# A change to a kernel

A Trainium2 kernel in Tile for eight cores. Each change is traced through the code before it is run; then its result is given, and at the end why.

## The inputs

From the reference program:

~~~python
kernel_name = 'mk_adj_resnorm_d4_adj_r2_275dcd'
~~~

The reference program's inputs, by name, type and shape, before any split over the cores:

~~~text
x: bfloat16 [2048, 256]
adj: bfloat16 [2048, 2048]
L0_gnn_weight: bfloat16 [256, 256]
L0_gnn_bias: bfloat16 [256]
L0_gnn_node_w: bfloat16 [256, 1]
L0_gnn_edge_w: bfloat16 [256, 256]
L1_gnn_W_sa: bfloat16 [256, 256]
L1_gnn_a_sa: bfloat16 [1, 512]
L1_gnn_W_gcnb: bfloat16 [256, 256]
L1_gnn_b_gcnb: bfloat16 [256]
L1_gnn_Wa: bfloat16 [1, 512]
L1_gnn_ba: bfloat16 [1]
L1_gnn_Wb: bfloat16 [1, 512]
L1_gnn_bb: bfloat16 [1]
L2_gnn_weight: bfloat16 [256, 256]
L3_gnn_W1: bfloat16 [256, 512]
L3_gnn_b1: bfloat16 [512]
L3_gnn_W2: bfloat16 [512, 512]
L3_gnn_b2: bfloat16 [512]
L3_gnn_W3: bfloat16 [512, 256]
L3_gnn_b3: bfloat16 [256]
~~~

## The kernel

This version passes the check below. Lines that stand in the diff are not repeated here, as marked.

~~~python
import concourse.bass as bass
from concourse import mybir
from concourse.masks import make_identity
BF = mybir.dt.bfloat16
F32 = mybir.dt.float32
ACT = mybir.ActivationFunctionType
OP = mybir.AluOpType
AX = mybir.AxisListType
GROUPS = [list(range(8))]
# ... lines 10 to 16 stand in the diff
def _body(tc, ins, outs):
    nc = tc.nc
# ... lines 19 to 25 stand in the diff
            return sb.tile(shape, dt, name=name, tag=SHARE.get(name, name))
        def PS(dt=F32):
            return pp.tile([128, 512 if dt == F32 else 1024], dt, name="ps", tag="ps")
        junkp = pj.tile([128, 512], F32, name="junkp")
        warmt = T([128, 512], BF, "warmt")
        V.memset(warmt[:], 0.0)
        ident = T([128, 128], BF, "ident")
        make_identity(nc, ident[:])
        identf = T([128, 128], F32, "identf")
        make_identity(nc, identf[:])
        onesf = T([128, 128], F32, "onesf")
        V.memset(onesf[:], 1.0)
        onesb = T([128, 128], BF, "onesb")
        V.memset(onesb[:], 1.0)
        mhalf = T([128, 1], F32, "mhalf")
# ... lines 41 to 89 stand in the diff
        def warm(n, rhs=None, cols=256):
            for _ in range(n):
                PE.matmul(junkp[:, 0:cols], lhsT=onesb[:], rhs=(warmt[:, 0:cols] if rhs is None else rhs), start=True, stop=True)
        def copy_s(out, in_):
            S.copy(out=out, in_=in_)
        def copy_v(out, in_):
            V.tensor_copy(out=out, in_=in_)
        def tr4(src):
            p = PS(BF)
            for k in range(2):
                for t in range(2):
                    PE.transpose(p[:, k * 256 + t * 128:k * 256 + (t + 1) * 128], src(t)[:, k * 128:(k + 1) * 128], ident[:])
# ... lines 102 to 285 stand in the diff
            V.tensor_scalar(out=out, in0=z, scalar1=mv[:, i, 0:1], scalar2=scale if scale is not None else rstd[:, i:i + 1], op0=OP.subtract, op1=OP.mult)
        def evac2(ps2, out):
            copy_v(out[0], ps2[0])
            copy_s(out[1], ps2[1])
        class Exchange:
            def __init__(self, outs):
                self.outs = outs
# ... lines 293 to 329 stand in the diff
        for k in range(2):
            PE.matmul(p[:, 0:256], lhsT=vlB[:, k, :], rhs=x1T[:, k, :], start=k == 0, stop=k == 1)
        slB = T([128, 256], F32, "slB")
# ... lines 333 to 349 stand in the diff
                PE.matmul(pr[:, t:t + 1], lhsT=AT[:, j % 2, j // 2, t * 128:(t + 1) * 128], rhs=onesb[:, 0:1], start=j == 0, stop=j == 15)
        warm(12)
        e1v = [e[:].bitcast(BF) for e in e1]
        sr99 = T([128, 2, 8], F32, "sr99")
        sr01 = T([128, 2, 8], F32, "sr01")
        E1T = T([128, 2, 8, 256], BF, "E1T")
        pT = [PS(), PS()]
        for t in range(2):
            for dk in range(2):
                for r in range(8):
                    PE.matmul(pT[dk][:, 0:256], lhsT=e1v[t][:, r, dk * 128:(dk + 1) * 128], rhs=AT[:, t, r, :], start=t == 0 and r == 0, stop=t == 1 and r == 7)
        def e_tile(t, r):
            tt = rot.tile([128, 256], F32, name="tt")
            V.scalar_tensor_tensor(out=tt[:], in0=slB[:], scalar=sr99[:, t, r:r + 1], in1=in1[:, t, r, :], op0=OP.add, op1=OP.max)
            S.activation(out=E1T[:, t, r, :], in_=tt[:], func=ACT.Exp, bias=sr01[:, t, r:r + 1], scale=-1.0)
        UT = T([128, 2, 2, 256], BF, "UT")
        at = T([128, 2, 2], F32, "at")
        wb = T([128, 2, 256], F32, "wb")
        for t in range(2):
            V.tensor_scalar(out=sr99[:, t, :], in0=e1[t][:, :, 128], scalar1=0.99, scalar2=None, op0=OP.mult)
            V.tensor_scalar(out=sr01[:, t, :], in0=e1[t][:, :, 128], scalar1=-0.01, scalar2=None, op0=OP.mult)
            for r in range(8):
                e_tile(t, r)
                if t == 0 and r in (3, 5):
                    in1_chunk(1, (r - 3) // 2)
                if t == 1 and r == 2:
                    evac2([q[:, 0:256] for q in pT], [UT[:, 1, 0, :], UT[:, 1, 1, :]])
        pU = [PS(), PS()]
        pb = [PS(), PS()]
        pl = PS()
        def u_mm(t, r):
            for dk in range(2):
                PE.matmul(pU[dk][:, 0:256], lhsT=e1v[t][:, r, dk * 128:(dk + 1) * 128], rhs=E1T[:, t, r, :], start=t == 0 and r == 0, stop=t == 1 and r == 7)
        for r in range(8):
            u_mm(0, r)
        for r in range(3):
            u_mm(1, r)
        for t in range(2):
            for k in range(2):
                PE.matmul(pl[:, 2 * t:2 * t + 2], lhsT=x1T[:, k, t * 128:(t + 1) * 128], rhs=wab[:, 2 + k, :], start=k == 0, stop=False)
                PE.matmul(pl[:, 2 * t:2 * t + 2], lhsT=UT[:, 1, k, t * 128:(t + 1) * 128], rhs=wab[:, k, :], start=False, stop=False)
            PE.matmul(pl[:, 2 * t:2 * t + 2], lhsT=onesb[0:1, :], rhs=bab[:], start=False, stop=True)
        for t in range(2):
            for k in range(2):
                PE.matmul(pb[t][:, 0:256], lhsT=UT[:, 1, k, t * 128:(t + 1) * 128], rhs=Wgb[:, k, :], start=k == 0, stop=False)
            PE.matmul(pb[t][:, 0:256], lhsT=onesb[0:1, :], rhs=bgb[:], start=False, stop=True)
        for r in range(3, 8):
            u_mm(1, r)
        ps1 = PS()
        for t in range(2):
            for j in range(16):
                PE.matmul(ps1[:, t:t + 1], lhsT=E1T[:, j // 8, j % 8, t * 128:(t + 1) * 128], rhs=onesb[:, 0:1], start=j == 0, stop=j == 15)
        S.activation(out=at[:].rearrange("p t c -> p (t c)"), in_=pl[:, 0:4], func=ACT.Exp, scale=-1.0)
        V.tensor_scalar(out=at[:], in0=at[:], scalar1=1.0, scalar2=None, op0=OP.add)
        V.reciprocal(out=at[:], in_=at[:])
        S.preload_act_table_set("exp_and_others")
        for t in range(2):
            S.activation(out=wb[:, t, :], in_=pb[t][:, 0:256], func=ACT.Copy, scale=at[:, t, 1:2])
        rsum = T([128, 2], F32, "rsum")
        dinv = T([128, 2], F32, "dinv")
        dnz = T([128, 2], F32, "dnz")
        V.tensor_scalar(out=rsum[:], in0=pr[:, 0:2], scalar1=1.0, scalar2=None, op0=OP.add)
        V.tensor_scalar(out=dnz[:], in0=rsum[:], scalar1=0.0, scalar2=None, op0=OP.not_equal)
        V.tensor_scalar(out=dinv[:], in0=dnz[:], scalar1=-1.0, scalar2=1.0, op0=OP.mult, op1=OP.add)
        V.tensor_tensor(out=rsum[:], in0=rsum[:], in1=dinv[:], op=OP.add)
        G.tensor_tensor(out=dinv[:], in0=rsum[:], in1=mhalf[:].broadcast_to([128, 2]), op=OP.pow)
        V.tensor_tensor(out=dinv[:], in0=dinv[:], in1=dnz[:], op=OP.mult)
        e2 = [T([128, 8, 256], BF, f"e2{t}") for t in range(2)]
        ex = Exchange(e2)
        evac2([q[:, 0:256] for q in pU], [UT[:, 0, 0, :], UT[:, 0, 1, :]])
        r1 = T([128, 2], F32, "r1")
        V.tensor_scalar(out=r1[:], in0=ps1[:, 0:2], scalar1=1e-5, scalar2=None, op0=OP.add)
        V.reciprocal(out=r1[:], in_=r1[:])
        V.tensor_tensor(out=r1[:], in0=r1[:], in1=at[:, :, 0], op=OP.mult)
        z1 = T([128, 2, 256], F32, "z1")
        m2 = T([128, 2, 256], BF, "m2")
        y2 = T([128, 2, 256], BF, "y2")
        rd = T([128, 2], F32, "rd")
        pa = [PS(), PS()]
        for t in range(2):
            for k in range(2):
                PE.matmul(pa[t][:, 0:256], lhsT=UT[:, 0, k, t * 128:(t + 1) * 128], rhs=Wsa[:, k, :], start=k == 0, stop=k == 1)
        diagd = T([128, 2, 128], BF, "diagd")
        dg = T([128, 2, 128], F32, "dg")
        dB = T([128, 256], BF, "dB")
        warm(12)
        for t in range(2):
            w = junk[:, t, :]
            V.scalar_tensor_tensor(out=w, in0=pa[t][:, 0:256], scalar=r1[:, t:t + 1], in1=wb[:, t, :], op0=OP.mult, op1=OP.add)
            S.activation(out=w, in_=w, func=ACT.Tanh, scale=0.5)
        for t in range(2):
            V.scalar_tensor_tensor(out=z1[:, t, :], in0=m1[t][:, 0:256], scalar=2.0, in1=junk[:, t, :], op0=OP.mult, op1=OP.add)
            stats_pool(2 + t, z1[:, t, :], 4e-5)
            V.tensor_scalar(out=dg[:, t, :], in0=identf[:], scalar1=dinv[:, t:t + 1], scalar2=None, op0=OP.mult)
            V.tensor_scalar(out=diagd[:, t, :], in0=ident[:], scalar1=dinv[:, t:t + 1], scalar2=None, op0=OP.mult)
            V.tensor_tensor(out=rd[:, t:t + 1], in0=rstd[:, 2 + t:3 + t], in1=dinv[:, t:t + 1], op=OP.mult)
            normalize(2 + t, z1[:, t, :], y2[:, t, :], rd[:, t:t + 1])
            ex.send(y2[:, t, :])
        S.preload_act_table_set("natural_log_exp_and_others")
        p = PS()
        PE.matmul(p[:, 0:256], lhsT=onesf[:], rhs=dg[:].rearrange("p t i -> p (t i)"), start=True, stop=True)
        copy_v(dB[:], p[:, 0:256])
        ATd = T([128, 2, 8, 256], BF, "ATd")
        for t in range(2):
            for h in range(2):
                V.tensor_tensor(out=ATd[:, t, 4 * h:4 * h + 4, :], in0=AT[:, t, 4 * h:4 * h + 4, :], in1=dB[:].unsqueeze(1).broadcast_to([128, 4, 256]), op=OP.mult)
        for t in range(2):
            normalize(2 + t, z1[:, t, :], m2[:, t, :])
        b12f = T([128, 2, 4], F32, "b12f")
        V.tensor_copy(out=b12f[:], in_=b12[:])
        def agg(e, d0, at_, q, t, start, stop):
            for r in range(8):
                PE.matmul(q[:, 0:256], lhsT=e[t][:, r, d0:d0 + 128], rhs=at_[:, t, r, :], start=start and r == 0, stop=stop and r == 7, skip_group_check=True)
        pu = [PS(), PS()]
        for dk in range(2):
            for t in range(2):
                PE.matmul(pu[dk][:, t * 128:(t + 1) * 128], lhsT=y2[:, t, dk * 128:(dk + 1) * 128], rhs=diagd[:, t, :], start=t == 0, stop=False, skip_group_check=True)
        warm(12)
        for t in range(2):
            for dk in range(2):
                agg(e2, dk * 128, ATd, pu[dk], t, False, t == 1)
        e3 = [T([128, 8, 256], BF, f"e3{t}") for t in range(2)]
        ex = Exchange(e3)
        U2 = T([128, 2, 256], BF, "U2")
        evac2([q[:, 0:256] for q in pu], [U2[:, 0, :], U2[:, 1, :]])
        z2 = T([128, 2, 256], F32, "z2")
        m3 = T([128, 2, 256], BF, "m3")
        ps = [PS(), PS()]
        for t in range(2):
# ... lines 479 to 488 stand in the diff
            if t == 1:
                normalize(4, z2[:, 0, :], m3[:, 0, :])
                ex.send(m3[:, 0, :])
        normalize(5, z2[:, 1, :], m3[:, 1, :])
        ex.send(m3[:, 1, :])
        warm(14, m3[:, 0, :])
        pu = [PS(), PS()]
        for t in range(2):
            for dk in range(2):
                agg(e3, dk * 128, AT, pu[dk], t, t == 0, t == 1)
        e4 = [T([128, 8, 256], BF, f"e4{n}") for n in range(4)]
        ex = Exchange(e4)
        U3 = T([128, 2, 256], BF, "U3")
        evac2([q[:, 0:256] for q in pu], [U3[:, 0, :], U3[:, 1, :]])
        h1 = T([128, 4, 256], BF, "h1")
        def relu_bias(h, out, p, l):
            if h % 2:
                S.activation(out=out, in_=p, func=ACT.Relu, bias=b12f[:, l, h:h + 1], scale=1.0)
            else:
                V.tensor_scalar(out=out, in0=p, scalar1=b12f[:, l, h:h + 1], scalar2=0.0, op0=OP.add, op1=OP.max)
        for h in range(4):
            p = PS()
            for k in range(2):
                PE.matmul(p[:, 0:256], lhsT=W31[:, k, h * 128:(h + 1) * 128], rhs=U3[:, k, :], start=k == 0, stop=k == 1)
            relu_bias(h, h1[:, h, :], p[:, 0:256], 0)
        g4 = T([128, 4, 256], BF, "g4")
        for ch in range(2):
            for t in range(2):
                p = PS()
                for k in range(4):
                    PE.matmul(p[:, 0:256], lhsT=h1[:, k, t * 128:(t + 1) * 128], rhs=W32[:, k, ch * 256:(ch + 1) * 256], start=k == 0, stop=k == 3)
                n = ch * 2 + t
                (copy_v if t == 0 else copy_s)(g4[:, n, :], p[:, 0:256])
                ex.send(g4[:, n, :])
        warm(8)
        h2 = T([128, 4, 256], BF, "h2")
        ph = [PS() for _ in range(4)]
        for ch in range(2):
            for t in range(2):
                for dk in range(2):
                    agg(e4[2 * ch:2 * ch + 2], dk * 128, AT, ph[2 * ch + dk], t, t == 0, t == 1)
            for dk in range(2):
                relu_bias(2 * ch + dk, h2[:, 2 * ch + dk, :], ph[2 * ch + dk][:, 0:256], 1)
        e5 = [T([128, 8, 256], BF, f"e5{t}") for t in range(2)]
        ex = Exchange(e5)
        y5 = T([128, 2, 256], BF, "y5")
        for t in range(2):
            p = PS()
            for k in range(4):
                PE.matmul(p[:, 0:256], lhsT=h2[:, k, t * 128:(t + 1) * 128], rhs=W33[:, k, :], start=k == 0, stop=k == 3)
            evac2([p[:, 0:128], p[:, 128:256]], [y5[:, t, 0:128], y5[:, t, 128:256]])
            ex.send(y5[:, t, :])
        warm(14)
        e6 = [T([128, 8, 256], BF, f"e6{t}") for t in range(2)]
        z4 = T([128, 2, 256], F32, "z4")
        o4 = T([128, 2, 256], BF, "o4")
        ov = outs[0].rearrange("(r t p) f -> p t r f", r=8, t=2)
        ex = Exchange(e6)
        for t in range(2):
            p = PS()
            PE.matmul(p[:, 0:256], lhsT=onesb[0:1, :], rhs=b3r[:], start=True, stop=False)
            for u in range(2):
                for r in range(8):
                    PE.matmul(p[:, 0:256], lhsT=AT[:, u, r, t * 128:(t + 1) * 128], rhs=e5[u][:, r, :], start=False, stop=u == 1 and r == 7)
            V.tensor_tensor(out=z4[:, t, :], in0=p[:, 0:256], in1=m3[:, t, :], op=OP.add)
            stats(6 + t, z4[:, t, :])
            normalize(6 + t, z4[:, t, :], o4[:, t, :])
            ex.send(o4[:, t, :])
            nc.sync.dma_start(out=ov[:, t], in_=e6[t][:])
~~~

## The check

Each version is built for the chip and then run in the instruction-level simulator with its race detector on. The run must end, and the outputs must be finite and agree with the reference within bounds. A version can fail by a data race, a semaphore race, a deadlock, NaN or inf, wrong values, a read of memory that it has not written, or a refusal by the build. The simulator fills memory that was never written with NaN and refuses most reads of bytes that still belong to an earlier tile. Tile gives a tile its slot at its first write; tiles of one tag take their slots in the order in which the code first writes them, while other ready work may be reordered; a deadlock over slots is found when the kernel is built.

## Change 1, to the kernel above

~~~diff
--- before.py
+++ after.py
@@ -10,7 +10,7 @@
 POS = 9000000000000000.0
 BIG = 1e30
 def input_shard_spec():
-    return {"adj": (("core_a", "core_b", "hbm"), None)}
+    return {"adj": (("core_a", "core_b", "hbm"), None), "x": (("core_a", "core_b", "hbm"), None)}
 def kernel(tc, ins, outs):
     with tc.manual_schedule():
         _body(tc, ins, outs)
@@ -19,7 +19,7 @@
     PE, V, S, G = nc.tensor, nc.vector, nc.scalar, nc.gpsimd
     x = ins["x"]
     adj = ins["adj"]
-    SHARE = {"P": "b8b", "in1": "b8b", "mneg": "b8c", "e20": "b8c", "xT": "b8a", "e30": "b8a"}
+    SHARE = {"P": "b8b", "in1": "b8b", "mneg": "b8c", "e20": "b8c"}
     with tc.sbuf_pool(name="sb", bufs=1) as sb, tc.sbuf_pool(name="rot", bufs=4) as rot, \
             tc.psum_pool(name="pj", bufs=1) as pj, tc.psum_pool(name="pp", bufs=7) as pp:
         def T(shape, dt, name):
@@ -41,49 +41,51 @@
         V.memset(mhalf[:], -0.5)
         epsc = T([128, 1], F32, "epsc")
         V.memset(epsc[:], 1e-5)
-        pid = nc.sync.partition_id()
         E0 = T([128, 2, 256], BF, "E0")
-        xall = T([128, 16, 256], BF, "xall")
         xo = T([128, 2, 256], BF, "xo")
         A = T([128, 2, 2048], BF, "A")
-        xv = x[:, :].rearrange("(j p) d -> p j d", p=128)
+        W0x = T([128, 2, 257], BF, "W0x")
+        W0 = W0x[:, :, 0:256]
         av = adj[:, :].rearrange("(t p) j -> p t j", p=128)
+        nc.sync.dma_start(out=xo[:], in_=x[:, :].rearrange("(t p) d -> p t d", p=128))
         nc.scalar.dma_start(out=E0[:], in_=ins["L0_gnn_edge_w"][:, :].rearrange("(k p) d -> p k d", p=128))
-        nc.sync.dma_start(out=xo[:], in_=x[bass.ds(pid * 256, 256), :].rearrange("(t p) d -> p t d", p=128))
-        for c in range(4):
-            q = nc.scalar if c == 0 else nc.sync
-            q.dma_start(out=xall[:, 4 * c:4 * c + 4, :], in_=xv[:, 4 * c:4 * c + 4, :])
-            q.dma_start(out=A[:, :, c * 512:(c + 1) * 512], in_=av[:, :, c * 512:(c + 1) * 512])
+        for h in range(2):
+            for t in range(2):
+                nc.sync.dma_start(out=A[:, t, h * 1024:(h + 1) * 1024], in_=av[:, t, h * 1024:(h + 1) * 1024])
         S.preload_act_table_set("natural_log_exp_and_others")
-        def loadw(name, k, n, q=None):
+        def loadw(name, k, n):
             w = T([128, k, n], BF, name)
-            (q or nc.sync).dma_start(out=w[:], in_=ins[name][:, :].rearrange("(k p) d -> p k d", p=128))
+            nc.sync.dma_start(out=w[:], in_=ins[name][:, :].rearrange("(k p) d -> p k d", p=128))
             return w
         def loadrow(name, n, parts):
             w = T([parts, n], BF, name + "_row")
             nc.sync.dma_start(out=w[:], in_=ins[name][:].unsqueeze(0).broadcast_to([parts, n]) if parts > 1 else ins[name][:].unsqueeze(0))
             return w
+        def loadcol(out, vec):
+            nc.sync.dma_start(out=out, in_=vec.rearrange("(k p) -> p k", p=128))
         nw = T([128, 2], BF, "nw")
         b12 = T([128, 2, 4], BF, "b12")
         asa = T([128, 4], BF, "asa")
+        bc = T([128, 2], BF, "bc")
         wab = T([128, 4, 2], BF, "wab")
         bab = T([1, 2], BF, "bab")
         with nc.allow_non_contiguous_dma(reason="small"):
-            nc.sync.dma_start(out=nw[:], in_=ins["L0_gnn_node_w"][:, 0].rearrange("(k p) -> p k", p=128))
-            W0 = loadw("L0_gnn_weight", 2, 256)
+            nc.sync.dma_start(out=W0, in_=ins["L0_gnn_weight"][:, :].rearrange("(k p) d -> p k d", p=128))
             Wsa = loadw("L1_gnn_W_sa", 2, 256)
-            nc.sync.dma_start(out=asa[:], in_=ins["L1_gnn_a_sa"][0, :].rearrange("(k p) -> p k", p=128))
+            loadcol(asa[:], ins["L1_gnn_a_sa"][0, :])
+            loadcol(nw[:], ins["L0_gnn_node_w"][:, 0])
             biasB = loadrow("L0_gnn_bias", 256, 128)
+            loadcol(bc[:], ins["L0_gnn_bias"][:])
             Wgb = loadw("L1_gnn_W_gcnb", 2, 256)
-            nc.sync.dma_start(out=wab[:, :, 0], in_=ins["L1_gnn_Wa"][0, :].rearrange("(k p) -> p k", p=128))
-            nc.sync.dma_start(out=wab[:, :, 1], in_=ins["L1_gnn_Wb"][0, :].rearrange("(k p) -> p k", p=128))
+            loadcol(wab[:, :, 0], ins["L1_gnn_Wa"][0, :])
+            loadcol(wab[:, :, 1], ins["L1_gnn_Wb"][0, :])
             nc.sync.dma_start(out=bab[:, 0:1], in_=ins["L1_gnn_ba"][:].unsqueeze(0))
             nc.sync.dma_start(out=bab[:, 1:2], in_=ins["L1_gnn_bb"][:].unsqueeze(0))
             bgb = loadrow("L1_gnn_b_gcnb", 256, 1)
             W2 = loadw("L2_gnn_weight", 2, 256)
             W31 = loadw("L3_gnn_W1", 2, 512)
-            nc.sync.dma_start(out=b12[:, 0, :], in_=ins["L3_gnn_b1"][:].rearrange("(k p) -> p k", p=128))
-            nc.sync.dma_start(out=b12[:, 1, :], in_=ins["L3_gnn_b2"][:].rearrange("(k p) -> p k", p=128))
+            loadcol(b12[:, 0, :], ins["L3_gnn_b1"][:])
+            loadcol(b12[:, 1, :], ins["L3_gnn_b2"][:])
             W32 = loadw("L3_gnn_W2", 4, 512)
             W33 = loadw("L3_gnn_W3", 4, 256)
             b3r = loadrow("L3_gnn_b3", 256, 1)
@@ -102,184 +104,18 @@
             return p[:, 0:512]
         def flat(t):
             return t[:].rearrange("p k i -> p (k i)")
-        warm(4, cols=512)
-        ET = T([128, 2, 256], BF, "ET")
-        copy_v(flat(ET), tr4(lambda t: E0[:, t, :]))
-        Mhi = T([128, 2, 256], BF, "Mhi")
-        Mlo = T([128, 2, 256], BF, "Mlo")
-        pm = PS()
-        for dk in range(2):
-            for k in range(2):
-                PE.matmul(pm[:, dk * 256:(dk + 1) * 256], lhsT=ET[:, k, dk * 128:(dk + 1) * 128], rhs=ET[:, k, :], start=k == 0, stop=k == 1)
-        copy_s(flat(Mhi), pm[:])
-        xT = T([128, 2, 2048], BF, "xT")
-        mneg = T([128, 2, 2048], BF, "mneg")
-        AT = T([128, 2, 8, 256], BF, "AT")
-        P = T([128, 2, 2048], BF, "P")
-        PT = T([128, 2, 8, 256], BF, "PT")
-        mn = T([128, 2, 4], F32, "mn")
-        gmn = T([128, 2], F32, "gmn")
-        sm = T([128, 2, 4], F32, "sm")
-        fc = T([128, 2, 4], F32, "fc")
-        def xT_chunk(c, copy):
-            p = PS(BF)
-            for k in range(2):
-                for q in range(4):
-                    PE.transpose(p[:, k * 512 + q * 128:k * 512 + (q + 1) * 128], xall[:, 4 * c + q, k * 128:(k + 1) * 128], ident[:])
-            copy(xT[:, :, c * 512:(c + 1) * 512], p[:].rearrange("p (k j) -> p k j", k=2))
-        def mask_chunk(c):
-            V.tensor_scalar(out=mneg[:, :, c * 512:(c + 1) * 512], in0=A[:, :, c * 512:(c + 1) * 512], scalar1=0.0, scalar2=POS, op0=OP.is_le, op1=OP.mult)
-        def tr_chunk(src, c):
-            p = PS(BF)
-            for q in range(4):
-                o = (q % 2) * 512 + (q // 2) * 256
-                for t in range(2):
-                    PE.transpose(p[:, o + t * 128:o + (t + 1) * 128], src[:, t, (4 * c + q) * 128:(4 * c + q + 1) * 128], ident[:])
-            return p[:].rearrange("p (t r i) -> p t r i", t=2, r=2)
-        def AT_chunk(c, copy):
-            p = tr_chunk(A, c)
-            for t in range(2):
-                copy(AT[:, t, 2 * c:2 * c + 2, :], p[:, t])
-        def scores_mm(c):
-            ps = []
-            for t in range(2):
-                p = PS()
-                for k in range(2):
-                    PE.matmul(p[:], lhsT=g[:, k, t * 128:(t + 1) * 128], rhs=xT[:, k, c * 512:(c + 1) * 512], start=k == 0, stop=k == 1)
-                ps.append(p)
-            return ps
-        def scores_min(c, ps):
-            for t in range(2):
-                em = rot.tile([128, 512], F32, name="em")
-                V.tensor_tensor_reduce(out=em[:], in0=ps[t][:], in1=mneg[:, t, c * 512:(c + 1) * 512], scale=1.0, scalar=3e38,
-                                       op0=OP.add, op1=OP.min, accum_out=mn[:, t, c:c + 1])
-                if c == 3:
-                    V.tensor_reduce(out=gmn[:, t:t + 1], in_=mn[:, t, :], axis=AX.X, op=OP.min)
-                b = mn[:, t, c:c + 1] if c < 3 else gmn[:, t:t + 1]
-                S.activation(out=P[:, t, c * 512:(c + 1) * 512], in_=em[:], func=ACT.Exp, bias=b, scale=-1.0, accum_out=sm[:, t, c:c + 1])
-        xT_chunk(0, copy_v)
-        V.tensor_tensor(out=flat(Mlo), in0=pm[:], in1=flat(Mhi), op=OP.subtract)
-        xoT = T([128, 2, 256], BF, "xoT")
-        copy_v(flat(xoT), tr4(lambda t: xo[:, t, :]))
-        g = T([128, 2, 256], BF, "g")
-        p = PS()
-        for dk in range(2):
-            n = 0
-            for m in (Mhi, Mlo):
-                for k in range(2):
-                    PE.matmul(p[:, dk * 256:(dk + 1) * 256], lhsT=m[:, k, dk * 128:(dk + 1) * 128], rhs=xoT[:, k, :], start=n == 0, stop=n == 3)
-                    n += 1
-        V.tensor_scalar(out=flat(g), in0=p[:], scalar1=-1.0, scalar2=None, op0=OP.mult)
-        mask_chunk(0)
-        xT_chunk(1, copy_s)
-        s0 = scores_mm(0)
-        AT_chunk(0, copy_s)
-        scores_min(0, s0)
-        mask_chunk(1)
-        s1 = scores_mm(1)
-        xT_chunk(2, copy_v)
-        AT_chunk(1, copy_s)
-        scores_min(1, s1)
-        mask_chunk(2)
-        s2 = scores_mm(2)
-        xT_chunk(3, copy_v)
-        scores_min(2, s2)
-        mask_chunk(3)
-        s3 = scores_mm(3)
-        lp = PS()
-        for j in range(16):
-            for k in range(2):
-                PE.matmul(lp[:, j:j + 1], lhsT=xT[:, k, j * 128:(j + 1) * 128], rhs=nw[:, k:k + 1], start=k == 0, stop=k == 1)
-        for t in range(2):
-            for k in range(2):
-                PE.matmul(lp[:, 16 + t:17 + t], lhsT=xoT[:, k, t * 128:(t + 1) * 128], rhs=nw[:, k:k + 1], start=k == 0, stop=k == 1)
-        scores_min(3, s3)
-        for t in range(2):
-            S.activation(out=fc[:, t, :], in_=mn[:, t, :], func=ACT.Exp, bias=gmn[:, t:t + 1], scale=-1.0)
-        AT_chunk(3, copy_v)
-        AT_chunk(2, copy_s)
-        def scale_chunk(c):
-            for t in range(2):
-                V.tensor_scalar(out=P[:, t, c * 512:(c + 1) * 512], in0=P[:, t, c * 512:(c + 1) * 512], scalar1=fc[:, t, c:c + 1], scalar2=None, op0=OP.mult)
-        rs0 = T([128, 2], F32, "rs0")
-        lg = T([128, 18], F32, "lg")
-        lm = T([128, 1], F32, "lm")
-        gm = T([1, 1], F32, "gm")
-        ngm = T([128, 1], F32, "ngm")
-        le = T([128, 18], F32, "le")
-        ls = T([128, 1], F32, "ls")
-        sc0 = T([128, 2], F32, "sc0")
-        pu = [PS(), PS()]
-        scale_chunk(0)
-        def pt_chunk(c):
-            p = tr_chunk(P, c)
-            for t in range(2):
-                V.tensor_tensor(out=PT[:, t, 2 * c:2 * c + 2, :], in0=p[:, t], in1=AT[:, t, 2 * c:2 * c + 2, :], op=OP.mult)
-        def agg0(c, first, last):
-            for q in range(4):
-                for dk in range(2):
-                    j = 4 * c + q
-                    PE.matmul(pu[dk][:, 0:256], lhsT=xall[:, j, dk * 128:(dk + 1) * 128], rhs=PT[:, j % 2, j // 2, :], start=first and q == 0, stop=last and q == 3)
-        pt_chunk(3)
-        scale_chunk(1)
-        pt_chunk(0)
-        agg0(3, True, False)
-        scale_chunk(2)
-        pt_chunk(1)
-        agg0(0, False, False)
-        pt_chunk(2)
-        V.tensor_copy(out=lg[:], in_=lp[:, 0:18])
-        V.tensor_reduce(out=lm[:], in_=lg[:, 0:16], axis=AX.X, op=OP.max)
-        p = PS()
-        PE.transpose(p[0:1, 0:128], lm[:], identf[:])
-        agg0(1, False, False)
-        V.tensor_reduce(out=gm[:], in_=p[0:1, 0:128], axis=AX.X, op=OP.max, negate=True)
-        p = PS()
-        PE.matmul(p[:, 0:1], lhsT=onesf[0:1, :], rhs=gm[:], start=True, stop=True)
-        V.tensor_copy(out=ngm[:], in_=p[:, 0:1])
-        S.activation(out=le[:, 0:16], in_=lg[:, 0:16], func=ACT.Exp, bias=ngm[:], scale=1.0, accum_out=ls[:])
-        S.activation(out=le[:, 16:18], in_=lg[:, 16:18], func=ACT.Exp, bias=ngm[:], scale=1.0)
-        agg0(2, False, True)
-        p = PS()
-        PE.matmul(p[:, 0:1], lhsT=onesf[:], rhs=ls[:], start=True, stop=True)
-        V.memset(fc[:, :, 3:4], 1.0)
-        V.tensor_tensor(out=sm[:], in0=sm[:], in1=fc[:], op=OP.mult)
-        V.tensor_reduce(out=rs0[:], in_=sm[:], axis=AX.X, op=OP.add)
-        V.tensor_scalar(out=sc0[:], in0=rs0[:], scalar1=p[:, 0:1], scalar2=None, op0=OP.mult)
-        V.reciprocal(out=sc0[:], in_=sc0[:])
-        V.tensor_tensor(out=sc0[:], in0=sc0[:], in1=le[:, 16:18], op=OP.mult)
-        xb = T([128, 2, 256], F32, "xb")
-        for t in range(2):
-            V.tensor_tensor(out=xb[:, t, :], in0=xo[:, t, :], in1=biasB[:], op=OP.add)
-        WsaT = T([128, 2, 256], BF, "WsaT")
-        copy_s(flat(WsaT), tr4(lambda t: Wsa[:, t, :]))
-        arb = T([128, 2, 128], BF, "arb")
-        for k in range(2):
-            V.tensor_copy(out=arb[:, k, :], in_=asa[:, 2 + k:3 + k].broadcast_to([128, 128]))
-        p = PS()
-        for k in range(2):
-            PE.matmul(p[:, 0:256], lhsT=arb[:, k, :], rhs=WsaT[:, k, :], start=k == 0, stop=k == 1)
-        vrB = T([128, 256], F32, "vrB")
-        vst = T([128, 6], F32, "vst")
-        vmv = T([128, 2], F32, "vmv")
-        V.bn_stats(out=vst[:], in_=p[:, 0:256])
-        V.bn_aggr(out=vmv[:], in_=vst[:])
-        V.tensor_scalar(out=vrB[:], in0=p[:, 0:256], scalar1=vmv[:, 0:1], scalar2=None, op0=OP.subtract)
-        pv = PS()
-        for dk in range(2):
-            for k in range(2):
-                PE.matmul(pv[:, dk:dk + 1], lhsT=WsaT[:, k, dk * 128:(dk + 1) * 128], rhs=asa[:, k:k + 1], start=k == 0, stop=k == 1)
         st = T([128, 16, 6], F32, "st")
         mv = T([128, 16, 2], F32, "mv")
         rstd = T([128, 16], F32, "rstd")
-        def stats(i, z):
+        def moments(i, z):
             V.bn_stats(out=st[:, i, :], in_=z)
             V.bn_aggr(out=mv[:, i, :], in_=st[:, i, :])
+        def stats(i, z):
+            moments(i, z)
             S.activation(out=rstd[:, i:i + 1], in_=mv[:, i, 1:2], func=ACT.Ln, bias=epsc[:], scale=1.0)
             S.activation(out=rstd[:, i:i + 1], in_=rstd[:, i:i + 1], func=ACT.Exp, scale=-0.5)
         def stats_pool(i, z, eps):
-            V.bn_stats(out=st[:, i, :], in_=z)
-            V.bn_aggr(out=mv[:, i, :], in_=st[:, i, :])
+            moments(i, z)
             V.tensor_scalar(out=mv[:, i, 1:2], in0=mv[:, i, 1:2], scalar1=eps, scalar2=None, op0=OP.add)
             G.tensor_tensor(out=rstd[:, i:i + 1], in0=mv[:, i, 1:2], in1=mhalf[:, 0:1], op=OP.pow)
         def normalize(i, z, out, scale=None):
@@ -293,37 +129,241 @@
                 self.cm = tc.collective(replica_groups=GROUPS, shared_outs=[o[:] for o in outs], sems=len(outs))
                 self.cc = self.cm.__enter__()
                 self.n = 0
-            def send(self, src):
+            def send(self, src, pat="p f", opat=None):
                 o, sem = self.outs[self.n], self.cc.sems[self.n]
-                inc = self.cc.remote_dma_broadcast_einops(o[:], src, remote_sem=sem, repeat="R p f -> S p R f")
+                inc = self.cc.remote_dma_broadcast_einops(o[:], src, remote_sem=sem, repeat=f"R {pat} -> S p R {pat[2:]}")
                 self.cc.wait_inc(sem, inc, acquire=[o[:]])
                 self.n += 1
                 if self.n == len(self.outs):
                     self.cm.__exit__(None, None, None)
+        warm(4, cols=512)
+        xTg = [T([128, 8, 256], BF, f"xTg{u}") for u in range(2)]
+        Sg = T([128, 8, 514], BF, "Sg")
+        ex = Exchange([xTg[0], xTg[1], Sg])
+        xoT = T([128, 2, 2, 128], BF, "xoT")
+        p = PS(BF)
+        for u in range(2):
+            for k in range(2):
+                PE.transpose(p[:, u * 256 + k * 128:u * 256 + (k + 1) * 128], xo[:, u, k * 128:(k + 1) * 128], ident[:])
+        copy_v(xoT[:, 0].rearrange("p k i -> p (k i)"), p[:, 0:256])
+        copy_s(xoT[:, 1].rearrange("p k i -> p (k i)"), p[:, 256:512])
+        for u in range(2):
+            ex.send(xoT[:, u].rearrange("p k i -> p (k i)"))
+        ET = T([128, 2, 256], BF, "ET")
+        copy_v(flat(ET), tr4(lambda t: E0[:, t, :]))
+        Mhi = T([128, 2, 256], BF, "Mhi")
+        Mlo = T([128, 2, 256], BF, "Mlo")
+        pm = [PS(), PS()]
+        for dk in range(2):
+            for k in range(2):
+                PE.matmul(pm[dk][:, 0:256], lhsT=ET[:, k, dk * 128:(dk + 1) * 128], rhs=ET[:, k, :], start=k == 0, stop=k == 1)
+            copy_s(Mhi[:, dk, :], pm[dk][:, 0:256])
+        for dk in range(2):
+            V.tensor_tensor(out=Mlo[:, dk, :], in0=pm[dk][:, 0:256], in1=Mhi[:, dk, :], op=OP.subtract)
+        mneg = T([128, 4, 2, 512], BF, "mneg")
+        AT = T([128, 2, 8, 256], BF, "AT")
+        P = T([128, 2, 4, 512], BF, "P")
+        PT = T([128, 2, 8, 256], BF, "PT")
+        mn = T([128, 2, 4], F32, "mn")
+        gmn = T([128, 2], F32, "gmn")
+        sm = T([128, 2, 4], F32, "sm")
+        fc = T([128, 2, 4], F32, "fc")
+        fb = T([128, 2, 4], BF, "fb")
+        Av = A[:].rearrange("p t (r u q) -> p t r u q", u=2, q=128)
+        def mask_chunk(c):
+            u, h = c // 2, c % 2
+            for t in range(2):
+                V.tensor_scalar(out=mneg[:, c, t, :].rearrange("p (r q) -> p r q", q=128), in0=Av[:, t, 4 * h:4 * h + 4, u, :], scalar1=0.0, scalar2=POS, op0=OP.is_le, op1=OP.mult)
+        def AT_chunk(c, copy):
+            u, h = c // 2, c % 2
+            p = PS(BF)
+            for q in range(4):
+                for t in range(2):
+                    PE.transpose(p[:, q * 256 + t * 128:q * 256 + (t + 1) * 128], Av[:, t, 4 * h + q, u, :], ident[:])
+            copy(AT[:, u, 4 * h:4 * h + 4, :].rearrange("p r i -> p (r i)"), p[:])
+        def scores_mm(c):
+            u, h = c // 2, c % 2
+            ps = []
+            for t in range(2):
+                p = PS()
+                for k in range(2):
+                    PE.matmul(p[:], lhsT=g[:, k, t * 128:(t + 1) * 128], rhs=xTg[u][:, 4 * h:4 * h + 4, k * 128:(k + 1) * 128], start=k == 0, stop=k == 1)
+                ps.append(p)
+            return ps
+        def scores_min(c, ps):
+            for t in range(2):
+                em = rot.tile([128, 512], F32, name="em")
+                V.tensor_tensor_reduce(out=em[:], in0=ps[t][:], in1=mneg[:, c, t, :], scale=1.0, scalar=3e38,
+                                       op0=OP.add, op1=OP.min, accum_out=mn[:, t, c:c + 1])
+                if c == 3:
+                    V.tensor_reduce(out=gmn[:, t:t + 1], in_=mn[:, t, :], axis=AX.X, op=OP.min)
+                    S.activation(out=fc[:, t, :], in_=mn[:, t, :], func=ACT.Exp, bias=gmn[:, t:t + 1], scale=-1.0)
+                b = mn[:, t, c:c + 1] if c < 3 else gmn[:, t:t + 1]
+                S.activation(out=P[:, t, c, :], in_=em[:], func=ACT.Exp, bias=b, scale=-1.0, accum_out=sm[:, t, c:c + 1])
+        AT_chunk(0, copy_v)
+        g = T([128, 2, 256], BF, "g")
+        pg = [PS(), PS()]
+        for dk in range(2):
+            n = 0
+            for m in (Mhi, Mlo):
+                for k in range(2):
+                    PE.matmul(pg[dk][:, 0:256], lhsT=m[:, k, dk * 128:(dk + 1) * 128], rhs=xoT[:, :, k, :], start=n == 0, stop=n == 3)
+                    n += 1
+        mask_chunk(0)
+        V.tensor_scalar(out=g[:, 0, :], in0=pg[0][:, 0:256], scalar1=-1.0, scalar2=None, op0=OP.mult)
+        S.activation(out=g[:, 1, :], in_=pg[1][:, 0:256], func=ACT.Copy, scale=-1.0)
+        AT_chunk(1, copy_s)
+        s0 = scores_mm(0)
+        scores_min(0, s0)
+        s1 = scores_mm(1)
+        mask_chunk(1)
+        scores_min(1, s1)
+        WsaT = T([128, 2, 256], BF, "WsaT")
+        W0T = T([128, 2, 256], BF, "W0T")
+        copy_v(flat(WsaT), tr4(lambda t: Wsa[:, t, :]))
+        copy_v(flat(W0T), tr4(lambda t: W0x[:, t, 0:256]))
+        asv = asa[:].rearrange("p (s k) -> p s k", s=2)
+        psm = pj.tile([128, 64], F32, name="psm")
+        for dk in range(2):
+            for k in range(2):
+                PE.matmul(psm[:, 2 * dk:2 * dk + 2], lhsT=WsaT[:, k, dk * 128:(dk + 1) * 128], rhs=asv[:, :, k], start=k == 0, stop=k == 1)
+        pvl = psm[:, 0:4].rearrange("p (k s) -> p k s", s=2)
+        pvs = T([128, 2, 2], F32, "pvs")
+        vrc = T([128, 2], BF, "vrc")
+        vr0 = T([128, 2], BF, "vr0")
+        V.tensor_copy(out=pvs[:], in_=pvl)
+        V.tensor_copy(out=vr0[:], in_=pvs[:, :, 1])
+        s2 = scores_mm(2)
+        for k in range(2):
+            PE.matmul(psm[:, 4:5], lhsT=onesb[:], rhs=vr0[:, k:k + 1], start=k == 0, stop=k == 1)
+        AT_chunk(2, copy_s)
+        mask_chunk(2)
+        V.scalar_tensor_tensor(out=vrc[:], in0=psm[:, 4:5].broadcast_to([128, 2]), scalar=-1.0 / 256, in1=pvs[:, :, 1], op0=OP.mult, op1=OP.add)
+        scores_min(2, s2)
+        s3 = scores_mm(3)
+        for dk in range(2):
+            for k in range(2):
+                PE.matmul(psm[:, 6 + dk:7 + dk], lhsT=W0T[:, k, dk * 128:(dk + 1) * 128], rhs=vrc[:, k:k + 1], start=k == 0, stop=k == 1)
+        copy_s(W0x[:, :, 256], psm[:, 6:8])
+        mask_chunk(3)
+        So = T([128, 2, 257], BF, "So")
+        pS = [PS(), PS()]
+        for t in range(2):
+            for k in range(2):
+                PE.matmul(pS[t][:, 0:257], lhsT=xoT[:, t, k, :], rhs=W0x[:, k, :], start=k == 0, stop=k == 1)
+        copy_s(So[:, 0, :], pS[0][:, 0:257])
+        copy_s(So[:, 1, :], pS[1][:, 0:257])
+        ex.send(So[:].rearrange("p t f -> p (t f)"))
+        AT_chunk(3, copy_v)
+        scores_min(3, s3)
+        lp = psm[:, 16:34]
+        for j in range(16):
+            for k in range(2):
+                PE.matmul(lp[:, j:j + 1], lhsT=xTg[j // 8][:, j % 8, k * 128:(k + 1) * 128], rhs=nw[:, k:k + 1], start=k == 0, stop=k == 1)
+        for t in range(2):
+            for k in range(2):
+                PE.matmul(lp[:, 16 + t:17 + t], lhsT=xoT[:, t, k, :], rhs=nw[:, k:k + 1], start=k == 0, stop=k == 1)
+        bcB = T([128, 2, 128], BF, "bcB")
+        xb = T([128, 2, 256], F32, "xb")
+        for k in range(2):
+            G.tensor_copy(out=bcB[:, k, :], in_=bc[:, k:k + 1].broadcast_to([128, 128]))
+        for t in range(2):
+            G.tensor_tensor(out=xb[:, t, :], in0=xo[:, t, :], in1=biasB[:], op=OP.add)
+        for t in range(2):
+            for k in range(2):
+                PE.matmul(psm[:, 8 + t:9 + t], lhsT=xoT[:, t, k, :], rhs=vrc[:, k:k + 1], start=k == 0, stop=False)
+            for k in range(2):
+                PE.matmul(psm[:, 8 + t:9 + t], lhsT=bcB[:, k, :], rhs=vrc[:, k:k + 1], start=False, stop=k == 1)
+        lg = T([128, 18], F32, "lg")
+        xbv = T([128, 2], F32, "xbv")
+        lm = T([128, 1], F32, "lm")
+        gm = T([1, 1], F32, "gm")
+        ngm = T([128, 1], F32, "ngm")
+        le = T([128, 18], F32, "le")
+        ls = T([128, 1], F32, "ls")
+        rs0 = T([128, 2], F32, "rs0")
+        sc0 = T([128, 2], F32, "sc0")
+        dgf = T([128, 2, 3, 128], BF, "dgf")
+        V.tensor_copy(out=fb[:], in_=fc[:])
+        V.tensor_copy(out=fc[:], in_=fb[:])
+        for c in range(3):
+            for t in range(2):
+                V.tensor_scalar(out=dgf[:, t, c, :], in0=ident[:], scalar1=fc[:, t, c:c + 1], scalar2=None, op0=OP.mult)
+        V.tensor_copy(out=lg[:], in_=lp)
+        V.tensor_copy(out=xbv[:], in_=psm[:, 8:10])
+        V.tensor_reduce(out=lm[:], in_=lg[:, 0:16], axis=AX.X, op=OP.max)
+        pz = [PS(), PS()]
+        def pt_chunk(c):
+            u, h = c // 2, c % 2
+            p = PS(BF)
+            for q in range(4):
+                for t in range(2):
+                    o, s = p[:, q * 256 + t * 128:q * 256 + (t + 1) * 128], P[:, t, c, q * 128:(q + 1) * 128]
+                    if c < 3:
+                        PE.matmul(o, lhsT=s, rhs=dgf[:, t, c, :], start=True, stop=True)
+                    else:
+                        PE.transpose(o, s, ident[:])
+            for n in range(2):
+                V.tensor_tensor(out=PT[:, u, 4 * h + 2 * n:4 * h + 2 * n + 2, :].rearrange("p r i -> p (r i)"), in0=p[:, n * 512:(n + 1) * 512],
+                                in1=AT[:, u, 4 * h + 2 * n:4 * h + 2 * n + 2, :].rearrange("p r i -> p (r i)"), op=OP.mult)
+        def agg0(c, first, last):
+            u, h = c // 2, c % 2
+            for q in range(4):
+                for t in range(2):
+                    r = 4 * h + q
+                    PE.matmul(pz[t][:, 0:257], lhsT=PT[:, u, r, t * 128:(t + 1) * 128], rhs=Sg[:, r, u * 257:(u + 1) * 257], start=first and q == 0, stop=last and q == 3)
+        pt_chunk(0)
+        pt_chunk(1)
+        p = PS()
+        PE.transpose(p[0:1, 0:128], lm[:], identf[:])
+        agg0(0, True, False)
+        pt_chunk(2)
+        V.tensor_reduce(out=gm[:], in_=p[0:1, 0:128], axis=AX.X, op=OP.max, negate=True)
+        agg0(1, False, False)
+        p = PS()
+        PE.matmul(p[:, 0:1], lhsT=onesf[0:1, :], rhs=gm[:], start=True, stop=True)
+        pt_chunk(3)
+        V.tensor_copy(out=ngm[:], in_=p[:, 0:1])
+        S.activation(out=le[:, 0:16], in_=lg[:, 0:16], func=ACT.Exp, bias=ngm[:], scale=1.0, accum_out=ls[:])
+        S.activation(out=le[:, 16:18], in_=lg[:, 16:18], func=ACT.Exp, bias=ngm[:], scale=1.0)
+        V.memset(fc[:, :, 3:4], 1.0)
+        V.tensor_tensor(out=sm[:], in0=sm[:], in1=fc[:], op=OP.mult)
+        V.tensor_reduce(out=rs0[:], in_=sm[:], axis=AX.X, op=OP.add)
+        agg0(2, False, False)
+        p = PS()
+        PE.matmul(p[:, 0:1], lhsT=onesf[:], rhs=ls[:], start=True, stop=True)
+        agg0(3, False, True)
+        V.tensor_scalar(out=sc0[:], in0=rs0[:], scalar1=p[:, 0:1], scalar2=None, op0=OP.mult)
+        V.reciprocal(out=sc0[:], in_=sc0[:])
+        V.tensor_tensor(out=sc0[:], in0=sc0[:], in1=le[:, 16:18], op=OP.mult)
+        bigT = T([128, 2, 8, 256], BF, "bigT")
+        def big_chunk(t, h):
+            V.tensor_scalar(out=bigT[:, t, 4 * h:4 * h + 4, :], in0=AT[:, t, 4 * h:4 * h + 4, :], scalar1=0.0, scalar2=BIG, op0=OP.is_equal, op1=OP.mult)
+        for t in range(2):
+            for h in range(2):
+                big_chunk(t, h)
         e1 = [T([128, 8, 129], F32, f"e1{t}") for t in range(2)]
         ex = Exchange(e1)
-        U = T([128, 2, 256], BF, "U0")
-        evac2([q[:, 0:256] for q in pu], [U[:, 0, :], U[:, 1, :]])
         z = T([128, 2, 256], F32, "z0")
         m1f = [T([128, 129], F32, f"m1{t}") for t in range(2)]
         m1 = [m[:].bitcast(BF) for m in m1f]
         junk = T([128, 2, 256], F32, "junk")
         dot = T([128, 2], F32, "dot")
-        ps = [PS(), PS()]
-        for t in range(2):
-            for k in range(2):
-                PE.matmul(ps[t][:, 0:256], lhsT=U[:, k, t * 128:(t + 1) * 128], rhs=W0[:, k, :], start=k == 0, stop=k == 1)
-        warm(10)
-        for t in range(2):
-            V.scalar_tensor_tensor(out=z[:, t, :], in0=ps[t][:, 0:256], scalar=sc0[:, t:t + 1], in1=xb[:, t, :], op0=OP.mult, op1=OP.add)
-            stats(t, z[:, t, :])
-            V.scalar_tensor_tensor(out=junk[:, t, :], in0=z[:, t, :], scalar=1.0, in1=vrB[:], op0=OP.mult, op1=OP.mult, accum_out=dot[:, t:t + 1])
+        def x1_out(t):
             normalize(t, z[:, t, :], m1[t][:, 0:256])
             V.tensor_tensor(out=m1f[t][:, 128:129], in0=dot[:, t:t + 1], in1=rstd[:, t:t + 1], op=OP.mult)
             ex.send(m1f[t][:])
+        for t in range(2):
+            S.activation(out=dot[:, t:t + 1], in_=pz[t][:, 256:257], func=ACT.Identity, bias=xbv[:, t:t + 1], scale=sc0[:, t:t + 1])
+            V.scalar_tensor_tensor(out=z[:, t, :], in0=pz[t][:, 0:256], scalar=sc0[:, t:t + 1], in1=xb[:, t, :], op0=OP.mult, op1=OP.add)
+            stats(t, z[:, t, :])
+            if t == 1:
+                x1_out(0)
+        x1_out(1)
+        warm(10)
         vlB = T([128, 2, 128], BF, "vlB")
         for k in range(2):
-            copy_s(vlB[:, k, :], pv[:, k:k + 1].broadcast_to([128, 128]))
+            copy_s(vlB[:, k, :], pvs[:, k, 0:1].broadcast_to([128, 128]))
         x1T = T([128, 2, 256], BF, "x1T")
         copy_v(flat(x1T), tr4(lambda t: m1[t]))
         p = PS()
@@ -333,17 +373,11 @@
         copy_s(slB[:], p[:, 0:256])
         sl01 = T([128, 256], BF, "sl01")
         V.tensor_scalar(out=sl01[:], in0=p[:, 0:256], scalar1=0.01, scalar2=None, op0=OP.mult)
-        bigT = T([128, 2, 8, 256], BF, "bigT")
         in1 = T([128, 2, 8, 256], BF, "in1")
-        def big_chunk(t, h):
-            V.tensor_scalar(out=bigT[:, t, 4 * h:4 * h + 4, :], in0=AT[:, t, 4 * h:4 * h + 4, :], scalar1=0.0, scalar2=BIG, op0=OP.is_equal, op1=OP.mult)
         def in1_chunk(t, h):
             V.tensor_tensor(out=in1[:, t, 4 * h:4 * h + 4, :], in0=bigT[:, t, 4 * h:4 * h + 4, :], in1=sl01[:].unsqueeze(1).broadcast_to([128, 4, 256]), op=OP.add)
-        for t in range(2):
-            for h in range(2):
-                big_chunk(t, h)
-                if t == 0:
-                    in1_chunk(t, h)
+        for h in range(2):
+            in1_chunk(0, h)
         pr = PS()
         for t in range(2):
             for j in range(16):
@@ -479,10 +513,6 @@
             for k in range(2):
                 PE.matmul(ps[t][:, 0:256], lhsT=U2[:, k, t * 128:(t + 1) * 128], rhs=W2[:, k, :], start=k == 0, stop=k == 1)
         warm(12)
-        def tail(ps, base, resid, out, first):
-            for t in range(2):
-                first(t)
-                V.bn_stats(out=st[:, base + t, :], in_=z2[:, t, :])
         for t in range(2):
             V.scalar_tensor_tensor(out=z2[:, t, :], in0=ps[t][:, 0:256], scalar=0.0, in1=m2[:, t, :], op0=OP.max, op1=OP.add)
             stats(4 + t, z2[:, t, :])
~~~

### Trace

1. The hunks, in order.
   - `input_shard_spec`: `x` is now sharded by rows.
   - `SHARE`: tag `b8a` goes, so `e30` gets its own 4 KiB slot. The line with `pj` `bufs=1` and `pp` `bufs=7` is unchanged context.
   - Loads: `xall` and `pid` go, `W0x` (257 columns) and `bc` arrive, and `xo` comes from local `x`.
   - Layer 0: `xTg`, `Sg` and a three-part `Exchange` replace the local x transposes. `mneg`, `P` and `PT` are rearranged by `c = 2u + h`. There is a new PSUM tile `psm` in `pj`. `dgf`, `fb` and `pz` replace the `scale_chunk` work and `pu`.
   - Exchange class: `send` gains `pat` and `opat`.
   - x1: `dot` is now made from `pz[t][:, 256:257]`, and `bigT` moves up.
   - `tail` is removed.

2. Sharding. `x[:, :].rearrange("(t p) d -> p t d", p=128)` gives t = 2 if the shard has 256 rows. `adj` has the same spec and its view `"(t p) j -> p t j"` fills `A[128, 2, 2048]`, so 2048 rows over eight cores leave 256 rows. The shapes agree.

3. Gather of x. `Exchange([xTg[0], xTg[1], Sg])` makes three outputs with three semaphores. Sends 0 and 1 carry `xoT[:, u]` flattened to [128, 256] into `[128, 8, 256]`. Send 2 carries `So` flattened to 2·257 = 514 into `[128, 8, 514]`. After send 2, `self.n == 3` calls `__exit__`. The next `ex = Exchange(e1)` comes later in the code, so the two do not nest. Is `opat` used? It is not; the default leaves it idle. With `pat="p f"`, `pat[2:]` is `"f"`, so the repeat string equals the earlier `"R p f -> S p R f"`. This closes.

4. Index mapping. For u, r and q the column of `A` is r·256 + u·128 + q, as `Av` splits `(r u q)`. `xTg[u][:, r, k*128 + q]` holds feature block k of row r·256 + u·128 + q. For c = 0 (u 0, h 0) scores use `xTg[0][:, 0:4, 0:128]`, which is 512 columns, against `mneg[:, 0, t, :]` written from `Av[:, t, 0:4, 0, :]`. For c = 3 (u 1, h 1) both use r = 4..7, u = 1. `AT[:, u, r, i]` has the layout that later lines read as `AT[:, t, r, :]`. In `agg0`, `PT[:, u, r, ...]` meets `Sg[:, r, u*257:(u+1)*257]`, the same row block. The values map correctly.

5. Column 256 of `W0x`. The DMA writes columns 0 to 255 only. `copy_s(W0x[:, :, 256], psm[:, 6:8])` writes the last one before `rhs=W0x[:, k, :]` reads it. `tr4` for `W0T` reads only 0:256. Nothing unwritten is read here.

6. PSUM space. The printed code has `junkp = pj.tile([128, 512], F32, name="junkp")`, which is 512·4 = 2048 bytes, one bank. The diff adds `psm = pj.tile([128, 64], F32, name="psm")`, which is 256 bytes. Does `psm` fit beside `junkp`?
   - The two tiles carry different names and no `tag`, so the default tag differs and each tag gets its own slot with `bufs=1`.
   - A PSUM tile is padded to a whole bank, so `psm` takes 2048 bytes.
   - `pp` has the one tag `"ps"` with `bufs=7`; each of its tiles is 512·4 or 1024·2 = 2048 bytes, giving 7 banks.
   - Total: 7 + 1 + 1 = 9 banks, 9·2048 = 18432 bytes a partition. The Trainium skill's PSUM page gives 8 banks of 2 KiB, 16384 bytes.
   
   Before the change the sum was 7 + 1 = 8 banks, exactly full. Does any line lower `bufs`? The pool line appears as context in the second hunk, with 7. It is not altered, so the sum exceeds PSUM by one bank.

7. Could `psm` reuse the slot of `junkp`? `warm` writes `junkp` in `warm(4, cols=512)` before `psm` is first written and again in `warm(10)` and later, so both tiles are live across the layer. If both shared one slot, `psm` would wait on a release of `junkp`, whose later writers come after `psm` in the code. That reading would be a cycle found at the build instead of a refusal. The names differ, so the space refusal is the reading that the lines support.

8. `pt_chunk`, operands. `p = PS(BF)` is a bf16 PSUM tile. For c = 0, 1, 2 the code runs `PE.matmul(o, lhsT=s, rhs=dgf[:, t, c, :], start=True, stop=True)` with `o` a slice of that tile. Is a plain matmul allowed a bf16 output? The Trainium skill's PSUM page says that on trn2 TensorE writes fp32, except transposes, which write the input dtype. This matmul scales by a diagonal and is not a transpose. So twenty-four instructions (3 chunks, 4 q, 2 t) have an output that trn2 does not allow. Whether the builder checks this is not printed, but it is a second ground for refusal. For c = 3, `PE.transpose` into bf16 is within the rule.

9. Accumulation groups in `psm`. Columns 0:4, 4:5, 6:8, 8:10 and 16:34 share one bank. Each group opens with `start=k == 0` and closes before the next opens, so a cleared bit hits only finished sums, whose data stays. In the 8 + t groups, two matmuls with `xoT` and two with `bcB` run consecutively. This closes. `agg0` interleaves `pz[0]` and `pz[1]`, which are separate tiles, hence separate banks; 257·4 = 1028 bytes fits one bank.

10. Engines. The new GpSimd work reads `bc`, `xo` and `biasB`, all SBUF, and writes SBUF. `scalar_tensor_tensor` for `vrc` has `psm` as its one PSUM tensor and `pvs` in SBUF. `S.activation` for `dot` reads PSUM with SBUF scale and bias, and `xbv` is copied earlier from `psm[:, 8:10]`. These are legal.

11. Factors. `fc` for c < 3 is rounded through `fb` to bf16, then used for both `dgf` and `sm`, so numerator and denominator agree. `fc[:, :, 3:4]` is set to 1.0 before the product with `sm`, and chunk 3 uses `gmn` directly. Values close.

12. Slots of `ps`. At a crowded place of layer 0, `s3` (2), `pS` (2) and the `AT_chunk(3)` tile are live, five of seven, and each has a printed reader before the next request. No cycle shows if seven slots existed.

13. SBUF. `xall` (8192) and `xT` (8192) go, while `xTg` (8192), `Sg` (8224) and an unshared `e30` (4096) come with smaller tiles; growth is near 5.5 KiB. The verdict does not need the total.

14. Weighing. Step 6 is certain on every schedule and is met at the build: nine banks are requested of eight. Step 8 is also met at the build, as an output dtype that trn2 does not allow. The gather, indices and values show no fault. The forecast is a refusal by the build, for PSUM space first.

Verdict before the run: the build refuses it (chance of passing: 5 in 100).

### Result

The version was refused by the build.

~~~text
AssertionError: matmul output must be fp32 out.dtype=bfloat16
~~~

## Trying a fix

Step 8 found it: `out.dtype=bfloat16` is `o`, a slice of `PS(BF)` in `pt_chunk`, written by `PE.matmul` with `dgf`. To keep the scale in the matmul, the repair must supply fp32 tiles within one bank: two q per tile. Steps 6 and 13 need space cures too: `psm` inside `junkp`, `e30` on `b8b`.

~~~diff
--- before.py
+++ after.py
@@ -20,5 +20,5 @@
     x = ins["x"]
     adj = ins["adj"]
-    SHARE = {"P": "b8b", "in1": "b8b", "mneg": "b8c", "e20": "b8c"}
+    SHARE = {"P": "b8b", "in1": "b8b", "e30": "b8b", "mneg": "b8c", "e20": "b8c"}
     with tc.sbuf_pool(name="sb", bufs=1) as sb, tc.sbuf_pool(name="rot", bufs=4) as rot, \
             tc.psum_pool(name="pj", bufs=1) as pj, tc.psum_pool(name="pp", bufs=7) as pp:
@@ -224,5 +224,5 @@
         copy_v(flat(W0T), tr4(lambda t: W0x[:, t, 0:256]))
         asv = asa[:].rearrange("p (s k) -> p s k", s=2)
-        psm = pj.tile([128, 64], F32, name="psm")
+        psm = junkp[:, 256:320]
         for dk in range(2):
             for k in range(2):
@@ -296,14 +296,14 @@
         def pt_chunk(c):
             u, h = c // 2, c % 2
-            p = PS(BF)
-            for q in range(4):
-                for t in range(2):
-                    o, s = p[:, q * 256 + t * 128:q * 256 + (t + 1) * 128], P[:, t, c, q * 128:(q + 1) * 128]
-                    if c < 3:
-                        PE.matmul(o, lhsT=s, rhs=dgf[:, t, c, :], start=True, stop=True)
-                    else:
-                        PE.transpose(o, s, ident[:])
             for n in range(2):
-                V.tensor_tensor(out=PT[:, u, 4 * h + 2 * n:4 * h + 2 * n + 2, :].rearrange("p r i -> p (r i)"), in0=p[:, n * 512:(n + 1) * 512],
+                p = PS(BF if c == 3 else F32)
+                for q in range(2 * n, 2 * n + 2):
+                    for t in range(2):
+                        o, s = p[:, (q % 2) * 256 + t * 128:(q % 2) * 256 + (t + 1) * 128], P[:, t, c, q * 128:(q + 1) * 128]
+                        if c < 3:
+                            PE.matmul(o, lhsT=s, rhs=dgf[:, t, c, :], start=True, stop=True)
+                        else:
+                            PE.transpose(o, s, ident[:])
+                V.tensor_tensor(out=PT[:, u, 4 * h + 2 * n:4 * h + 2 * n + 2, :].rearrange("p r i -> p (r i)"), in0=p[:, 0:512],
                                 in1=AT[:, u, 4 * h + 2 * n:4 * h + 2 * n + 2, :].rearrange("p r i -> p (r i)"), op=OP.mult)
         def agg0(c, first, last):
~~~

Each fp32 tile holds 512 columns, one bank, and is read at once. `psm` uses columns 256 to 319, which `warm` leaves alone after its 512-column call, so eight banks suffice. SBUF would come to about 214080 bytes against about 212,800; `e30` on `b8b`, free after `in1`, saves 4096. Remaining risk: a fault in the new gather or a race on the shared bank. Chance of passing: 77 in 100.

The patched version passed the check.

The run confirms that the patched set builds and passes the check; it was not run on a chip. It cures the fault: the diagonal still scales in the matmul, now into fp32 tiles. The cause says that steps 6 and 13 "need space cures too"; no run tested `e30` on `b8b` alone, and step 13 claims no overflow. Given up: separate slots, and chunks 0 to 2 take two `ps` tiles each, as does chunk 3.

## Why change 1 failed

The rule is that of the Trainium skill's PSUM page, which step 8 applies: on trn2 TensorE writes fp32, and a transpose is the exception, since it writes its input dtype uncast. Before the change `tr_chunk` moved `P` through a bfloat16 PSUM tile with `PE.transpose`, and `scale_chunk` had already applied `fc` to chunks 0 to 2 in SBUF by `V.tensor_scalar`, so no matmul had a bfloat16 output.

On a chip. The build refuses this version, so no program exists and nothing reaches a chip.

The trace in hindsight. Step 8 holds the real cause, with the right line and rule and a right count of 24, but step 14 put another cause first. Its "for PSUM space first" is false: the matmul output assertion came first.

Step 8's open doubt, "Whether the builder checks this is not printed", is settled: it does.

Step 6's sum of 9 banks against 8 holds, but no message confirms a refusal for it, since no run had the matmul cured and `psm` in its own tile. The patched version keeps `psm` in columns 256 to 319 of `junkp`, so 7 + 1 = 8 banks. Step 7's separate slots rest on the default tags and are likewise untested.

To carry over. When a transpose through a bfloat16 PSUM tile is turned into a matmul, for example to fold a diagonal scale in, check the output dtype: on trn2, of TensorE's instructions only the transpose may write bfloat16 there.
